# A change to a kernel

A Trainium2 kernel in raw Bass for eight cores. Each change is traced through the code before it is run; then its result is given, and at the end why.

## The inputs

From the reference program:

~~~python
kernel_name = 'mk_perceiver_d2_seqx_r8_d35dc0'
~~~

The reference program's inputs, by name, type and shape, before any split over the cores:

~~~text
x: float32 [4, 128, 128]
ctx_1024: float32 [4, 2048, 128]
mask_BxS2_bf1: bool [4, 2048]
L0_xattn_ln_x_g: float32 [128]
L0_xattn_ln_x_b: float32 [128]
L0_xattn_ln_l_g: float32 [128]
L0_xattn_ln_l_b: float32 [128]
L0_xattn_qn_g: float32 [64]
L0_xattn_kn_g: float32 [64]
L0_xattn_Wq: float32 [128, 1024]
L0_xattn_Wkv: float32 [128, 2048]
L0_xattn_Wout: float32 [1024, 128]
L0_xattn_bout: float32 [128]
L0_attn_Wq: float32 [128, 1024]
L0_attn_bq: float32 [1024]
L0_attn_Wk: float32 [128, 1024]
L0_attn_bk: float32 [1024]
L0_attn_Wv: float32 [128, 1024]
L0_attn_bv: float32 [1024]
L0_attn_Wo: float32 [1024, 128]
L0_attn_bo: float32 [128]
L0_attn_W1: float32 [128, 512]
L0_attn_b1: float32 [512]
L0_attn_W2: float32 [512, 128]
L0_attn_b2: float32 [128]
L0_attn_g1: float32 [128]
L0_attn_be1: float32 [128]
L0_attn_g2: float32 [128]
L0_attn_be2: float32 [128]
L0_ffn_Wqkv: float32 [6, 128, 3072]
L0_ffn_q_scale: float32 [6, 64]
L0_ffn_k_scale: float32 [6, 64]
L0_ffn_Wo: float32 [6, 1024, 128]
L0_ffn_ln_g: float32 [6, 128]
L0_ffn_ln_b: float32 [6, 128]
L0_ffn_W1: float32 [6, 128, 682]
L0_ffn_b1: float32 [6, 682]
L0_ffn_W2: float32 [6, 341, 128]
L0_ffn_b2: float32 [6, 128]
L1_xattn_Wq_c: float32 [128, 128]
L1_xattn_bq_c: float32 [128]
L1_xattn_Wk_s: float32 [128, 128]
L1_xattn_bk_s: float32 [128]
L1_xattn_Wv_s: float32 [128, 128]
L1_xattn_bv_s: float32 [128]
L1_xattn_Wq_s: float32 [128, 128]
L1_xattn_bq_s: float32 [128]
L1_xattn_Wk_c: float32 [128, 128]
L1_xattn_bk_c: float32 [128]
L1_xattn_Wv_c: float32 [128, 128]
L1_xattn_bv_c: float32 [128]
L1_xattn_Wg: float32 [128, 256]
L1_xattn_bg: float32 [128]
L1_attn_Wq: float32 [128, 128]
L1_attn_Wk: float32 [128, 128]
L1_attn_Wv: float32 [128, 128]
L1_attn_Wc: float32 [128, 128]
L1_attn_Ltri: float32 [16, 8, 8]
L1_ffn_router_w: float32 [8, 128]
L1_ffn_router_bias: float32 [8]
L1_ffn_sw1: float32 [128, 256]
L1_ffn_sw3: float32 [128, 256]
L1_ffn_sw2: float32 [256, 128]
L1_ffn_ew1: float32 [8, 128, 128]
L1_ffn_ew2: float32 [8, 128, 128]
~~~

## The kernel

This version passes the check below. Parts that the changes do not touch are left out, as marked.

~~~python
from contextlib import ExitStack
import concourse.bass as bass
import numpy as np
from concourse import mybir
from concourse.alu_op_type import AluOpType as ALU
F32 = mybir.dt.float32
BF16 = mybir.dt.bfloat16
F16 = mybir.dt.float16
U8 = mybir.dt.uint8
U32 = mybir.dt.uint32
ACT = mybir.ActivationFunctionType
AX = mybir.AxisListType
P = 128
# ... lines 14 to 16 left out
N = B * P
D = 128
H = 16
DH = 64
INNER = H * DH
PAIRS = INNER // P
CTX = 2048
# ... lines 24 to 28 left out
        self.eng, self.sem, self.done = eng, sem, 0
    def link(self, ins):
        ins.then_inc(self.sem, 1)
        self.done += 1
        self.eng.wait_ge(self.sem, self.done)
# ... lines 34 to 46 left out
    def sb(self, name, shape, dt=F32):
        return self.ctx.enter_context(self.nc.sbuf_tensor(f"{self.name}_{name}", shape, dt))
    def ps(self, name, shape, dt=F32):
        return self.ctx.enter_context(self.nc.psum_tensor(f"{self.name}_{name}", shape, dt))
    def sem(self, name):
        return self.nc.alloc_semaphore(f"{self.name}_{name}")
class Norm:
# ... lines 54 to 58 left out
    def vector(self, eng, own, src, dst, count, part=None):
        nc = self.nc
        first, end = part or (0, self.tiles)
        for t in range(first, end):
            last = nc.vector.bn_stats(self.stat[:, t, :], src[:, t, :])
        own.link(last)
        for t in range(first, end):
            last = nc.vector.bn_aggr(self.mv[:, t, :], self.stat[:, t, :])
        own.link(last)
        nc.vector.tensor_scalar(self.var[:, first:end], self.mv[:, first:end, 1], 1e-5, None, ALU.add).then_inc(self.var_ready, 1)
        eng.wait_ge(self.rstd_ready, count)
        for t in range(first, end):
            last = nc.vector.tensor_scalar(dst[:, t, :], src[:, t, :], self.mv[:, t, 0:1], self.rstd[:, t:t + 1],
                                           ALU.subtract, ALU.mult)
        return last
    def pool(self, eng, count, part=None):
        first, end = part or (0, self.tiles)
        eng.wait_ge(self.var_ready, count)
        self.nc.gpsimd.tensor_tensor(self.rstd[:, first:end], self.var[:, first:end], self.mhalf[:, 0:end - first], ALU.pow).then_inc(self.rstd_ready, 1)
# ... lines 78 to 94 left out
class TransformerWeights:
    FF = int(D * 4 * 2 / 3)
    FT = (FF + P - 1) // P
    LOADS, CONSTANTS = 8, 3
    def __init__(self, s):
# ... lines 100 to 102 left out
        self.tables, self.band, self.shift = s.sb("lt_tables", [P, 4, DH]), s.sb("lt_band", [P, P]), s.sb("lt_shift", [P, P])
# ... lines 104 to 107 left out
    def load_constants(self, sp, io):
        sp.dma_start(self.tables[:].rearrange("p a n -> p (a n)"), io["rotary"]).then_inc(self.const_in, 16)
        sp.dma_start(self.band[:], io["band"]).then_inc(self.const_in, 16)
        sp.dma_start(self.shift[:], io["shift"]).then_inc(self.const_in, 16)
# ... lines 112 to 131 left out
        self.before = s.sb("ca_before", [P, P])
# ... lines 133 to 160 left out
class ContextSide:
    def __init__(self, s):
        self.raw = s.sb("ctx_raw", [P, CT, D])
        self.k_T, self.q_T = s.sb("ctx_k_T", [P, CTX]), s.sb("ctx_q_T", [P, 2, P])
# ... lines 165 to 172 left out
def latent_cross_attention(nc, io, g):
    KT = CT + 1
    KEYS = KT * P
    NT = KT + 1
    LAG = 3
# ... lines 178 to 183 stand in the diff
    EARLY = 2
    GROUPS = [range(a, min(a + 4, KT)) for a in range(0, KT, 4)]
    NG = len(GROUPS)
# ... lines 187 to 192 stand in the diff
        w_kv = s.sb("w_kv", [P, 2 * INNER])
        w_out = s.sb("w_out", [P, PAIRS, D])
        cols = s.sb("cols", [P, 8])
# ... lines 196 to 206 left out
        xn_T = s.sb("xn_T", [P, KEYS])
        maskb = s.sb("maskb", [P, CTX], U8)
        pen = s.sb("pen", [P, KEYS])
        ss, root, inv, rn = (s.sb(n, [P, 2, H]) for n in ("ss", "root", "inv", "rn"))
        err = s.sb("err", [P, H])
        keys = s.sb("keys", [P, KT, PAIRS, P])
        queries = s.sb("queries", [P, PAIRS, P])
        keys_b = keys[:].bitcast(BF16).rearrange("p t c (k a) -> p t c k a", a=2)
        queries_b = queries[:].bitcast(BF16).rearrange("p c (k a) -> p c k a", a=2)
# ... lines 216 to 219 left out
        p_T = s.sb("p_T", [P, RING, 2, 2, BANK], F16)
        unused = w_q[:].bitcast(BF16)[:, 0:2 * BANK].rearrange("p (e n) -> p e n", e=2)
        sq = prob[:].rearrange("p r e n -> p (r e n)")[:, 0:2 * INNER].rearrange("p (a n) -> p a n", a=2)
# ... lines 223 to 230 stand in the diff
        x_halves = s.sb("x_halves", [P, KT, 2, D + 2], F16)
        flat_xn = xn_T[:]
        att_T = flat_xn[:, 0:INNER].rearrange("p (c q) -> p c q", q=P)
        bound, over = s.sb("bound", [P, 2, D + 1]), s.sb("over", [P, D])
        bounds = keys[:, 0, :, :].rearrange("p c k -> p (c k)")[:, 0:4 * (D + 1)].rearrange("p (a d) -> p a d", a=4)
# ... lines 236 to 238 left out
        bank = s.ps("bank", [P, 8, BANK])
# ... lines 240 to 246 left out
        pen_ready = s.sem("pen_ready")
        proj_ready, sq_ready, ss_ready, root_ready, inv_ready, rn_ready, kn_ready = (s.sem(n) for n in
            ("proj_ready", "sq_ready", "ss_ready", "root_ready", "inv_ready", "rn_ready", "kn_ready"))
# ... lines 250 to 257 stand in the diff
            ("summed", "rsum_ready", "o_even", "o_odd", "o_turned", "oT_ready", "v_ready", "att_ready"))
        latn_ready, latT_turned, latT_ready = s.sem("latn_ready"), s.sem("latT_turned"), s.sem("latT_ready")
        y_ready, x_ready = s.sem("y_ready"), s.sem("x_ready")
        mask_dram = io["mask_BxS2_bf1"]
        x_res, ident = g["x_res"], g["ident"]
        block = ctx.enter_context(nc.Block())
        def rough_banks(p, c):
            first = 2 * (c % 3) if p == 0 else 4
            return first, first + 1
        def sim_banks(u):
            return 2 * (u % 2), 2 * (u % 2) + 1
        def half(e):
            return slice(e * DH, (e + 1) * DH)
        def masked_until(p, c):
            return 2 * (p * NG + c + 1)
# ... lines 273 to 277 left out
        def _(sp):
            for c in range(4):
                tiles = slice(4 * c, 4 * c + 4)
                sp.dma_start(ctx_raw[:, tiles, :], context(slice(0, 1))[:, tiles, :]).then_inc(ctx_in[c], 16)
            sp.dma_start(w_q[:], io["L0_xattn_Wq"]).then_inc(w_q_in, 16)
            sp.dma_start(w_kv[:, 0:INNER], io["L0_xattn_Wkv"][:, 0:INNER]).then_inc(w_k_in, 16)
            for j, n in enumerate(("qn_g", "kn_g")):
                gain_in = io["L0_xattn_" + n]
                for half in range(2):
                    sp.dma_start(cols[half * DH:(half + 1) * DH, 5 + j:6 + j], gain_in.rearrange("(p a) -> p a", a=1)).then_inc(gains_in, 16)
                sp.dma_start(gain_rows[:, j, :], row(gain_in)).then_inc(gains_in, 16)
            sp.dma_start(maskb[:], mask(slice(0, 1))).then_inc(mask_in, 16)
            sp.dma_start(w_kv[:, INNER:], io["L0_xattn_Wkv"][:, INNER:]).then_inc(w_in, 16)
# ... lines 291 to 297 stand in the diff
        AFFINE_LOADS = 8
        @block.gpsimd
        def _(pool):
# ... lines 301 to 305 left out
                nc.gpsimd.tensor_tensor(xn[:, t, :], xn[:, t, :], own_rows[:, 1, :], ALU.add).then_inc(xn_ready, 1)
            nc.gpsimd.memset(pen[:, CTX:KEYS], 0.0)
            latent = slice(CT, CT + 1)
# ... lines 309 to 317 stand in the diff
                        k = (t - 1) % 2
                        pool.wait_ge(inv_ready, t)
                        own.link(nc.gpsimd.tensor_tensor(err[:], inv[:, k, :], inv[:, k, :], ALU.mult))
# ... lines 321 to 326 stand in the diff
                    if 2 <= t < CT + 2:
                        affine_tokens(t - 2)
                nc.gpsimd.tensor_tensor(xn[:, CT, :], lat[:, 0, :], over[:], ALU.mult).then_inc(xn_ready, 1)
# ... lines 330 to 333 left out
                for u in range(UNITS):
                    n = len(GROUPS[u % NG]) * P
# ... lines 336 to 339 left out
        def _(pe):
            def project(b, t):
                if t >= LAG:
                    pe.wait_ge(kn_ready, b * NT + (t - LAG + 1))
# ... lines 344 to 350 left out
                keys = xn_T[:, tile * P:(tile + 1) * P]
                for c in range(2):
                    w = w_q[:, c * BANK:(c + 1) * BANK] if t == 0 else w_kv[:, c * BANK:(c + 1) * BANK]
                    mm = nc.tensor.matmul(bank[:, 2 * (t % LAG) + c, :], keys, w, start=True, stop=True)
                mm.then_inc(proj_ready, 1)
            def turn(b, t):
                pe.wait_ge(kn_ready, b * NT + (t + 1))
                if t == 0:
                    pe.wait_ge(xnT_ready, 5)
                for half in range(2):
                    if t >= 1:
                        pe.wait_ge(kept, 2 * t - 1 + half)
                    for c in range(PAIRS // 2):
                        k = half * (PAIRS // 2) + c
                        mm = nc.tensor.transpose(bank[:, 6 + half, c * P:(c + 1) * P], kn[:, t % 2, k * P:(k + 1) * P], ident[:])
                    mm.then_inc(kn_turned, 1)
            def rough_score(p, c):
                tiles, n = slice(GROUPS[c][0], GROUPS[c][-1] + 1), len(GROUPS[c]) * P
                if p == 0:
                    pe.wait_ge(kept, 2 * (GROUPS[c][-1] + 2))
                    if c < 3:
                        pe.wait_ge(kn_ready, NT - LAG + 1 + c)
                    else:
                        pe.wait_ge(masked, masked_until(0, c - 3))
# ... lines 375 to 381 stand in the diff
                    mm = nc.tensor.matmul(bank[:, rough_banks(p, c)[e], 0:n].rearrange("p (t k) -> p t k", k=P), queries_b[half(e), p, :, 1],
                                          keys_b[half(e), tiles, p, :, 1], start=True, stop=True)
                mm.then_inc(rough_ready, 1)
            def turn_shift(p):
                pe.wait_ge(shift_ready, p + 1)
                nc.tensor.transpose(bank[:, 4, 0:P], shift[:], ident[:]).then_inc(shift_turned, 1)
# ... lines 388 to 407 stand in the diff
                if c >= 2:
                    pe.wait_ge(xnT_ready, c)
                for j in range(4):
                    mm = nc.tensor.transpose(bank[:, 6 + c % 2, j * P:(j + 1) * P], z[:, 4 * c + j, :], ident[:])
                mm.then_inc(zT_ready, 1)
            def gather(u):
                p, c = u // NG, u % NG
# ... lines 415 to 428 left out
            def turn_gathered(p):
                pe.wait_ge(o_even, p + 1)
                pe.wait_ge(o_odd, p + 1)
                if p + 2 < PAIRS:
                    pe.wait_ge(masked, masked_until(p + 2, NG - 1))
# ... lines 434 to 436 left out
            def value(p):
                pe.wait_ge(oT_ready, p + 1)
                for e in range(2):
                    h = 2 * p + e
                    mm = nc.tensor.matmul(bank[half(e), 5, 2 * P:3 * P], w_kv[:, INNER + h * DH:INNER + (h + 1) * DH], o_T[:, e, :],
                                          start=True, stop=True)
                mm.then_inc(v_ready, 1)
            def put_out(pairs):
                pe.wait_ge(att_ready, pairs[-1] + 1)
                for c in pairs:
                    mm = nc.tensor.matmul(bank[:, 3, 0:P], att_T[:, c, :], w_out[:, c, :], start=(c == 0), stop=(c == PAIRS - 1))
                if pairs[-1] == PAIRS - 1:
# ... lines 449 to 455 stand in the diff
                mm = nc.tensor.transpose(bank[:, 5, t * P:(t + 1) * P], lat_n[:, t, :], ident[:])
            mm.then_inc(latT_turned, 1)
            def batch(b):
                for t in range(EARLY, NT + LAG):
                    if t < NT:
# ... lines 461 to 471 stand in the diff
                    p, c = u // NG, u % NG
                    maxima = MAXIMA_AT.get(c, ()) if p + 1 < PAIRS else ()
                    score(p, c)
                    if maxima:
                        rough_score(p + 1, maxima[0])
# ... lines 477 to 484 left out
                    if len(maxima) > 1:
                        rough_score(p + 1, maxima[1])
# ... lines 487 to 492 left out
            for c in range(4):
                turn_context(c)
                stay_warm(WARM[c + 1])
# ... lines 496 to 499 left out
        def _(act):
# ... lines 501 to 506 left out
            def square(b, t):
                act.wait_ge(proj_ready, b * NT + (t + 1))
                if t >= 2:
                    act.wait_ge(ss_ready, b * NT + (t - 1))
                src = bank[:, 2 * (t % LAG):2 * (t % LAG) + 2, :].rearrange("p a n -> p (a n)")
                nc.scalar.activation(sq[:, t % 2, :], src, ACT.Square, scale=DH ** -0.5).then_inc(sq_ready, 1)
            def square_root(b, t):
                act.wait_ge(ss_ready, b * NT + (t + 1))
                nc.scalar.activation(root[:, t % 2, :], ss[:, t % 2, :], ACT.Sqrt).then_inc(root_ready, 1)
            def keep_turned(b, t):
                for h in range(2):
                    act.wait_ge(kn_turned, 2 * t + 1 + h)
                    four = slice(4 * h, 4 * h + 4)
                    if t == 0:
                        act.wait_ge(gain_ready, 1)
                        nc.scalar.activation(queries[:, four, :].rearrange("p c k -> p (c k)"), bank[:, 6 + h, :], ACT.Copy,
                                             scale=cols[:, 4:5]).then_inc(kept, 1)
                    else:
# ... lines 525 to 531 stand in the diff
                act.wait_ge(sim_ready, u + 1)
                if u >= RING:
                    act.wait_ge(low_even, u - RING + 1)
                    act.wait_ge(low_odd, u - RING + 1)
                nc.scalar.activation(prob[:, u % RING, :, 0:n], bank[:, first:first + 2, 0:n], ACT.Exp, bias=exp_bias, scale=unit).then_inc(exp_ready, 1)
            def keep_prob(u):
                n = len(GROUPS[u % NG]) * P
# ... lines 539 to 541 left out
                nc.scalar.copy(p_T[:, u % RING, 0, :, 0:n], prob[:, u % RING, :, 0:n]).then_inc(p_high, 1)
# ... lines 543 to 554 left out
            nc.scalar.copy(xn_T[:, CTX:KEYS], lat_T[:, 0, :]).then_inc(xnT_ready, 1)
# ... lines 556 to 559 left out
            def batch(b):
                for t in range(NT + LAG):
                    if t < NT:
                        square(b, t)
                    if 1 <= t <= NT:
                        square_root(b, t - 1)
                    if t == NT:
                        preload(ACT.Exp)
                    if t >= LAG:
                        keep_turned(b, t - LAG)
# ... lines 570 to 579 stand in the diff
                    exponent(u)
                    keep_prob(u)
                    if c == BEHIND - 1 and p > 0:
# ... lines 583 to 593 left out
        def _(dve):
            own = Chain(dve, dve_own)
            def statistics(src, tiles, at=0):
                for t in tiles:
                    last = nc.vector.bn_stats(stat[:, at + t, :], src[:, t, :])
                own.link(last)
                for t in tiles:
                    last = nc.vector.bn_aggr(mv[:, at + t, :], stat[:, at + t, :])
                own.link(last)
                every = slice(at + tiles[0], at + tiles[-1] + 1)
                nc.vector.tensor_scalar(ve[:, every], mv[:, every, 1], 1e-5, None, ALU.add).then_inc(var_ready, 1)
            def standardise(src, dst, tiles, rstd_count, signal=None, at=0):
                dve.wait_ge(rstd_ready, rstd_count)
                for t in tiles:
                    last = nc.vector.tensor_scalar(dst[:, t, :], src[:, t, :], mv[:, at + t, 0:1], rstd[:, at + t:at + t + 1],
                                                   ALU.subtract, ALU.mult)
                    if signal:
                        last.then_inc(signal, 1)
                return last
# ... lines 613 to 620 stand in the diff
            def normalise(b, t):
                dve.wait_ge(rn_ready, b * NT + (t + 1))
                if t >= 2:
                    dve.wait_ge(kn_turned, 2 * (t - 1))
                src = bank[:, 2 * (t % LAG):2 * (t % LAG) + 2, :].rearrange("p a (h e) -> p (a h) e", e=DH)
                nc.vector.tensor_tensor(kn[:, t % 2, :].rearrange("p (h e) -> p h e", e=DH), src,
                                        rn[:, t % 2, :].unsqueeze(2).to_broadcast([P, H, DH]), ALU.mult).then_inc(kn_ready, 1)
            def weigh_gains():
                dve.wait_ge(gains_in, 16 * GAIN_LOADS)
                own.link(nc.vector.tensor_tensor(gain_rows[:, 0, :], gain_rows[:, 0, :], gain_rows[:, 1, :], ALU.mult))
                nc.vector.tensor_reduce(gain[:, 2:3], gain_rows[:, 0, :], AX.X, ALU.max)
                own.link(nc.vector.tensor_reduce(gain[:, 3:4], gain_rows[:, 0, :], AX.X, ALU.min, negate=True))
# ... lines 633 to 640 left out
            def mask_part(p, c):
                lo, n = c * BANK, len(GROUPS[c]) * P
                dve.wait_ge(rough_ready, p * NG + c + 1)
                for e in range(2):
                    if p + c > 0:
                        dve.wait_ge(masked, masked_until(p, c) - 3 + e)
                    nc.vector.tensor_tensor_reduce(out=unused[:, e, 0:n], in0=bank[:, rough_banks(p, c)[e], 0:n], in1=pen[:, lo:lo + n], scale=1.0,
                                                   scalar=-3e38, op0=ALU.add, op1=ALU.max, accum_out=mx[:, e, c:c + 1]).then_inc(masked, 1)
            def row_max(p):
                dve.wait_ge(masked, masked_until(p, NG - 1))
                if p == 0:
# ... lines 652 to 658 stand in the diff
                nc.vector.tensor_tensor(p_T[:, u % RING, 1, 0, 0:n], prob[:, u % RING, 0, 0:n], p_T[:, u % RING, 0, 0, 0:n],
                                        ALU.subtract).then_inc(low_even, 1)
            def normalise_gathered(p):
                dve.wait_ge(summed, NG * (p + 1))
# ... lines 663 to 670 left out
            def affine():
                dve.wait_ge(affine_in, 16 * AFFINE_LOADS)
                own.link(nc.vector.tensor_tensor(lat[:], lat_n[:], rows[:, 2:3, :].to_broadcast([P, B, D]), ALU.mult))
                nc.vector.tensor_tensor(lat[:], lat[:], rows[:, 3:4, :].to_broadcast([P, B, D]), ALU.add)
            def bound_tokens():
# ... lines 676 to 681 left out
                nc.vector.tensor_tensor(own_rows[:], rows[:, 0:2, :], over[:].unsqueeze(1).to_broadcast([P, 2, D]), ALU.mult).then_inc(over_ready, 1)
# ... lines 683 to 687 left out
            def attention(b):
                for t in range(NT + LAG):
                    if 2 <= t <= NT + 1:
                        normalise(b, t - 2)
                    if 1 <= t <= NT:
                        invert(b, t - 1)
                    if t == 2:
                        dve.wait_ge(mask_in, 16)
                        nc.vector.tensor_scalar(pen[:, 0:CTX].rearrange("a (t p) -> a t p", p=P), maskb[:].rearrange("a (p t) -> a t p", p=P),
# ... lines 697 to 704 stand in the diff
                    p, c = u // NG, u % NG
                    if c == 0 and p > 1:
                        attend(p - 2)
                    if p + 1 < PAIRS:
                        for k in MAXIMA_AT.get(c, ()):
                            mask_part(p + 1, k)
# ... lines 711 to 723 left out
            statistics(x_res, range(B), at=CT)
            measure(0)
            own.link(standardise(x_res, lat, range(B), 1, at=CT))
            statistics(lat, range(B), at=CT)
            measure(1)
            standardise(lat, lat_n, range(B), 3, at=CT).then_inc(latn_ready, 1)
# ... lines 730 to 740 left out
def linear_attention(nc, io, g):
# ... lines 742 to 744 left out
    PH = PAIRS // HALVES
    GROUPS = [range(0, 3), range(3, 6), range(6, PAIRS)]
    K_BANK, V_BANK, Q_BANK, SUM_BANK, MEET_BANK, TURN_BANK = 0, 2, 4, 0, 3, 6
    WARM = (8, 4, 4)
    WO_BANK, XT_BANK, F_BANK, Y_BANK, WARM_BANK = 0, 1, 2, 6, 7
    with ExitStack() as ctx:
# ... lines 751 to 765 left out
        bank = s.ps("bank", [P, 8, BANK])
# ... lines 767 to 775 left out
        x_res, ident = g["x_res"], g["ident"]
        block = ctx.enter_context(nc.Block())
        def part(i):
            return slice(i * BANK, (i + 1) * BANK)
# ... lines 780 to 782 left out
        def kept(n, e):
# ... lines 784 to 799 left out
        def _(pe):
            def stay_warm(n):
                for _ in range(n):
                    nc.tensor.matmul(bank[:, WARM_BANK, 0:P], ident[:], ident[:], start=True, stop=True)
            stay_warm(WARM[0])
# ... lines 805 to 825 left out
            stay_warm(WARM[1])
# ... lines 827 to 846 left out
            stay_warm(WARM[2])
# ... lines 848 to 857 left out
        def _(act):
# ... lines 859 to 863 left out
            nc.scalar.copy(src_T[:], bank[:, K_BANK, 0:P]).then_inc(srcT_ready, 1)
# ... lines 865 to 868 left out
            for i in range(HALVES):
                act.wait_ge(q_proj, i + 1)
                for c in range(PH):
                    p = i * PH + c
                    last = nc.scalar.activation(q_neg[:, p, :], bank[:, Q_BANK + i, c * P:(c + 1) * P], ACT.Relu, bias=col_nq[:, p:p + 1], scale=-1.0)
                mark = own.mark(last)
                for c in range(PH):
                    p = i * PH + c
                    last = nc.scalar.activation(q_pos[:, p, :], bank[:, Q_BANK + i, c * P:(c + 1) * P], ACT.Relu, bias=w.col_q[:, p:p + 1])
                last.then_inc(qpos_ready, 1)
                own.until(mark)
                half = slice(i * PH, (i + 1) * PH)
                nc.scalar.activation(q_exp[:, half, :], q_neg[:, half, :], ACT.Exp, scale=-1.0).then_inc(qexp_ready, 1)
            act.wait_ge(ones_ready, 1)
            for n in range(len(GROUPS)):
                act.wait_ge(kv_made, n + 1)
                nc.scalar.copy(kept(n, 1), sums(n, 1)).then_inc(kv_second, 1)
            nc.scalar.activation(warm[:], ident[:, 0:1], ACT.Gelu)
            act.wait_ge(o_turned, 1)
            nc.scalar.copy(o_T[:, 0:PH, :].rearrange("p c q -> p (c q)"), bank[:, TURN_BANK, :]).then_inc(oT_first, 1)
            act.wait_ge(x1_turned, 1)
            nc.scalar.copy(x1_T[:], bank[:, XT_BANK, 0:P]).then_inc(x1T_ready, 1)
# ... lines 891 to 894 left out
        def _(dve):
# ... lines 896 to 914 left out
            for i in range(HALVES):
                dve.wait_ge(qpos_ready, i + 1)
                dve.wait_ge(qexp_ready, i + 1)
                half = slice(i * PH, (i + 1) * PH)
                nc.vector.tensor_tensor(q_phi[:, half, :], q_pos[:, half, :], q_exp[:, half, :], ALU.add).then_inc(qphi_ready, 1)
            dve.wait_ge(ones_ready, 1)
            for n in range(len(GROUPS)):
                dve.wait_ge(kv_made, n + 1)
                nc.vector.tensor_copy(kept(n, 0), sums(n, 0)).then_inc(kv_first, 1)
            for n, pairs in enumerate(GROUPS):
# ... lines 925 to 930 left out
                nc.vector.tensor_tensor(o_tok[:, pairs[0] * P:(pairs[0] + m) * P].rearrange("p (h n) -> p h n", n=DH), num[:, :, 0:DH],
                                        den[:, heads].unsqueeze(2).to_broadcast([P, 2 * m, DH]), ALU.mult).then_inc(o_ready, 1)
# ... lines 933 to 946 left out
def local_transformer(nc, io, g):
# ... lines 948 to 950 left out
    FF = int(D * 4 * 2 / 3)
# ... lines 952 to 955 left out
    GROUPS = 2
    PG = PAIRS // GROUPS
    UNITS = 2 * GROUPS
    WG = PG * P
    STEPS = 2 * GROUPS
    KEYS, QUERIES = (0, 2), (1, 3)
# ... lines 962 to 965 left out
    OUT_BANK, OUT_TURN_BANK = ((0, 1), (2, 3)), (5, 6)
# ... lines 967 to 969 left out
    with ExitStack() as ctx:
# ... lines 971 to 973 left out
        tables, band, shift = w.tables, w.band, w.shift
# ... lines 975 to 986 left out
        mx = s.sb("mx", [P, UNITS, PG])
# ... lines 988 to 992 left out
        bank = s.ps("bank", [P, 8, BANK])
        small = [bank[:, SMALL_BANK[grp], 0:8 * HG].rearrange("p (a s h) -> p a s h", a=4, h=HG) for grp in range(GROUPS)]
        (dve_own, pool_own, zeros_ready, bf_ready, rot_ready, xc_ready, xT_made, xsT_ready, proj_ready, sq_ready, raw_ready,
         ss_ready, root_ready, rn_ready, key_ready, query_ready, v_made, v_ready) = (s.sem(n) for n in (
# ... lines 997 to 1005 left out
        x_res, ident = g["x_res"], g["ident"]
# ... lines 1007 to 1019 left out
        def _(pool):
# ... lines 1021 to 1031 left out
            for layer in range(LAYERS):
# ... lines 1033 to 1035 left out
                def make_keys(grp):
# ... lines 1037 to 1047 left out
                    nc.gpsimd.tensor_tensor(x, x, rn[:, m, :].unsqueeze(2).to_broadcast(heads), ALU.mult).then_inc(key_ready, 1)
# ... lines 1049 to 1054 left out
        def _(pe):
# ... lines 1056 to 1062 left out
            for layer in range(LAYERS):
# ... lines 1064 to 1067 left out
                def project(m):
                    first = (m % 2 == 0) * INNER + m // 2 * WG
                    nc.tensor.matmul(bank[:, m, :], xs_T[:], w_qkv[:, u, first:first + WG], start=True, stop=True).then_inc(proj_ready, 1)
                def stay_warm(n, at):
                    for i in range(n):
                        nc.tensor.matmul(bank[:, at, :], ident_b[:], band_b[:].unsqueeze(1).to_broadcast([P, PG, P]), start=True, stop=True)
# ... lines 1074 to 1091 left out
                def score(grp):
# ... lines 1093 to 1098 left out
                    for i in range(PG):
                        for e in range(2):
                            half = slice(e * DH, (e + 1) * DH)
# ... lines 1102 to 1187 left out
                for c in range(FT):
                    for lin, to in enumerate((GATE_BANK, LIN_BANK)):
                        first = (1 - lin) * FF + c * P
# ... lines 1191 to 1206 left out
        def _(act):
# ... lines 1208 to 1210 left out
            for layer in range(LAYERS):
# ... lines 1212 to 1218 left out
                def keep_raw(grp):
                    nc.scalar.copy(raw[:, grp, :], bank[:, KEYS[grp], :]).then_inc(raw_ready, 1)
                def square_root(grp):
                    wait(ss_ready, GROUPS, grp + 1)
                    nc.scalar.activation(root[:, 2 * grp:2 * grp + 2, :], small[grp][:, 0], ACT.Sqrt).then_inc(root_ready, 1)
                def keep_keys(grp):
                    wait(key_turned, GROUPS, grp + 1)
                    nc.scalar.copy(k_T[:, pairs(grp), :].rearrange("p c n -> p (c n)"), bank[:, STEP_TURN_BANK[0], :]).then_inc(kT_ready, 1)
                def keep_queries(grp):
                    wait(query_turned, GROUPS, grp + 1)
                    nc.scalar.copy(q_T[:, pairs(grp), :].rearrange("p c n -> p (c n)"), bank[:, STEP_TURN_BANK[1], :]).then_inc(qT_ready, 1)
# ... lines 1230 to 1232 left out
                def keep_prob(j):
                    wait(prob_turned, UNITS, j + 1)
                    nc.scalar.copy(p_T[:, j].rearrange("p c n -> p (c n)"), bank[:, PROB_BANK[j], :]).then_inc(pT_ready, 1)
                def keep_out(grp):
                    wait(out_turned, GROUPS, grp + 1)
                    nc.scalar.copy(o_T[:, pairs(grp), 1:1 + P], bank[:, OUT_TURN_BANK[grp], :].rearrange("p (c n) -> p c n", n=P)).then_inc(oT_ready, 1)
                def keep_values(grp):
                    wait(v_made, GROUPS, grp + 1)
                    nc.scalar.copy(v[:, grp * HG:(grp + 1) * HG, 0:DH], bank[:, V_BANK[grp], :].rearrange("p (h e) -> p h e", e=DH)).then_inc(v_ready, 1)
                wait(xT_made, 1, 1)
                nc.scalar.copy(xs_T[HALF:P, 1:P], bank[HALF:P, XT_BANK, 0:P - 1]).then_inc(xsT_ready, 1)
# ... lines 1244 to 1251 left out
                if beside:
                    act.wait_ge(side_turned, layer + 1)
                    n = len(CONTEXT_TILES[layer]) * P
                    nc.scalar.copy(ctx_T[:, 0:n], bank[:, SIDE_TURN_BANK, 0:n]).then_inc(sideT_ready, 1)
# ... lines 1256 to 1288 left out
        def _(dve):
# ... lines 1290 to 1295 left out
            for layer in range(LAYERS):
# ... lines 1297 to 1303 left out
                def bound_squares(grp, summed):
                    own.until(summed)
                    ss = small[grp][:, 0]
                    nc.vector.tensor_scalar(ss, ss, 1e-24, None, ALU.max).then_inc(ss_ready, 1)
                def rope_and_root(grp):
                    m, two = QUERIES[grp], slice(2 * grp, 2 * grp + 2)
                    heads = [P, HG, DH]
                    ss, norm_of, err, rn_q = (small[grp][:, k] for k in range(4))
# ... lines 1312 to 1336 left out
                    nc.vector.tensor_tensor(x, x, rn_q[:, 1, :].unsqueeze(2).to_broadcast(heads), ALU.mult).then_inc(query_ready, 1)
                def maximum(j):
                    wait(sim_ready, GROUPS, j // 2 + 1)
                    nc.vector.tensor_reduce(mx[:, j, :], bank[:, SCORE_BANK[j], :].rearrange("p (c n) -> p c n", n=P), AX.X, ALU.max).then_inc(max_ready, 1)
                    wait(max_ready, UNITS, j + 1)
                    nc.vector.tensor_tensor(prob[:, j, :].rearrange("p (c n) -> p c n", n=P), bank[:, SCORE_BANK[j], :].rearrange("p (c n) -> p c n", n=P),
                                            mx[:, j, :].unsqueeze(2).to_broadcast([P, PG, P]), ALU.subtract).then_inc(less_ready, 1)
# ... lines 1344 to 1346 left out
                def keep_out(j):
                    grp, e = j // 2, j % 2
                    half = bank[:, OUT_BANK[grp][e], 0:PG * (DH + 1)].rearrange("p (i d) -> p i d", d=DH + 1)
                    wait(pv_ready, UNITS, j + 1)
                    nc.vector.reciprocal(rsum[:, grp, e], half[:, :, DH]).then_inc(rsum_ready, 1)
                    wait(rsum_ready, UNITS, j + 1)
                    nc.vector.tensor_tensor(out[:, grp, :].rearrange("p (i e d) -> p e i d", e=2, d=DH)[:, e], half[:, :, 0:DH],
                                            rsum[:, grp, e].unsqueeze(2).to_broadcast([P, PG, DH]), ALU.mult).then_inc(out_ready, 1)
# ... lines 1355 to 1386 left out
def two_way_attention(nc, io, g):
# ... lines 1388 to 1390 left out
    with ExitStack() as ctx:
# ... lines 1392 to 1400 left out
        top, bias, psumr, rsum = (s.sb(n, [P, B]) for n in ("top", "bias", "psumr", "rsum"))
# ... lines 1402 to 1406 left out
        bank = s.ps("bank", [P, 8, BANK])
# ... lines 1408 to 1416 left out
        x_res, ident = g["x_res"], g["ident"]
# ... lines 1418 to 1422 left out
        def _(pe):
            def stay_warm(n):
                for _ in range(n):
                    nc.tensor.matmul(bank[:, WARM_BANK, 0:P], ident[:], ident[:], start=True, stop=True)
# ... lines 1427 to 1495 left out
        def _(act):
# ... lines 1497 to 1500 left out
            def keep_prob(c):
                act.wait_ge(p_turned, c + 1)
                nc.scalar.copy(p_T[:, 4 * c:4 * c + 4, :].rearrange("p t q -> p (t q)"), bank[:, c % 2, :]).then_inc(pT_ready, 1)
            def keep_context(b):
                act.wait_ge(c_ready, b + 1)
                nc.scalar.copy(c_T[:, b, :], bank[:, 2, 0:P]).then_inc(cT_ready, 1)
            act.wait_ge(char_turned, 1)
            nc.scalar.copy(char_T[:].rearrange("p b n -> p (b n)"), bank[:, 4, 0:N]).then_inc(charT_ready, 1)
# ... lines 1509 to 1523 left out
            nc.scalar.copy(p2_T[:].rearrange("p b e q -> p (b e q)"), bank[:, 6:8, :].rearrange("p a n -> p (a n)")[:, 0:2 * N]).then_inc(p2T_ready, 1)
            for e in range(2):
                act.wait_ge(both_turned, e + 1)
                nc.scalar.copy(both_T[:, :, e, :], bank[:, 4 + e, 0:N].rearrange("p (b n) -> p b n", b=B)).then_inc(bothT_ready, 1)
# ... lines 1528 to 1530 left out
        def _(dve):
# ... lines 1532 to 1540 left out
            for c in range(CK):
                dve.wait_ge(sc_ready, c + 1)
                last = nc.vector.tensor_reduce(tops[:, c:c + 1], bank[:, 4 + c, :], AX.X, ALU.max)
            own.link(last)
            own.link(nc.vector.tensor_reduce(top[:], tops[:], AX.X, ALU.max))
            nc.vector.tensor_scalar(bias[:], top[:], -SCALE, None, ALU.mult).then_inc(max_ready, 1)
# ... lines 1547 to 1550 left out
            nc.vector.tensor_tensor(prob2[:].rearrange("p b e n -> p (b e) n"), small,
                                    top2[:].rearrange("p b e -> p (b e)").unsqueeze(2).to_broadcast(per_row), ALU.subtract).then_inc(sub2_ready, 1)
# ... lines 1553 to 1564 left out
            nc.vector.tensor_tensor(both[:, :, 0, :], both[:, :, 0, :], rows[:, 0:1, :].to_broadcast([P, B, D]), ALU.add).then_inc(both_ready, 1)
# ... lines 1566 to 1580 left out
def causal_linear_attention(nc, io, g):
# ... lines 1582 to 1584 left out
    XT_BANK, Q_BANK, K_BANK, V_BANK, SUM_BANK, L_BANK, OUT_BANK, WARM_BANK = 0, 1, 2, 3, 4, 6, 7, 7
    WARM = (3, 4)
    with ExitStack() as ctx:
# ... lines 1588 to 1590 left out
        l_raw, l_mask, before = late.l_raw, late.l_mask, late.before
# ... lines 1592 to 1596 left out
        bank = s.ps("bank", [P, 8, BANK])
# ... lines 1598 to 1601 left out
        x_res, ident = g["x_res"], g["ident"]
# ... lines 1603 to 1610 left out
        def _(pe):
            def stay_warm(n):
                for _ in range(n):
                    nc.tensor.matmul(bank[:, WARM_BANK, 0:P], ident[:], ident[:], start=True, stop=True)
# ... lines 1615 to 1653 left out
        def _(dve):
# ... lines 1655 to 1663 left out
            for i in range(HALVES):
# ... lines 1665 to 1667 left out
                last = nc.vector.tensor_reduce(of_half(y[:], i), met[:, i], AX.X, ALU.add)
# ... lines 1669 to 1671 left out
def mixture_of_experts(nc, io, g):
# ... lines 1673 to 1678 left out
    with ExitStack() as ctx:
# ... lines 1680 to 1688 left out
        den, big, half = (s.sb(n, [P, B, 1]) for n in ("den", "big", "half"))
# ... lines 1690 to 1692 left out
        bank = s.ps("bank", [P, 8, BANK])
# ... lines 1694 to 1697 left out
        x_res, ident = g["x_res"], g["ident"]
# ... lines 1699 to 1703 left out
        def _(pe):
            def stay_warm(n):
                for _ in range(n):
                    nc.tensor.matmul(bank[:, WARM_BANK, 0:P], ident[:], ident[:], start=True, stop=True)
# ... lines 1708 to 1752 left out
        def _(dve):
# ... lines 1754 to 1757 left out
            for b in range(B):
                last = nc.vector.max(out=best[:, b, :], in_=sel[:, b, :])
            own.link(last)
            for b in range(B):
                last = nc.vector.max_index(out=idx[:, b, :], in_max=best[:, b, :], in_values=sel[:, b, :])
            indexed = own.mark(last)
            dve.wait_ge(silu_ready, 1)
            first = own.mark(nc.vector.tensor_tensor(silu[:, 0, :], bank[:, 2, 0:N], silu[:, 0, :], ALU.mult))
# ... lines 1766 to 1836 left out
def shape_constants():
    f = np.float32
    half = np.arange(0, DH, 2, dtype=f)
# ... lines 1840 to 1885 left out
        own = {f"in_{n}_dram": np.ascontiguousarray(arrays[f"in_{n}_dram"][b:b + 1]) for n in SPLIT}
# ... lines 1887 to 1892 left out
~~~

## The check

Each version is built for the chip and then run in the instruction-level simulator with its race detector on. The run must end, and the outputs must be finite and agree with the reference within bounds. A version can fail by a data race, a semaphore race, a deadlock, NaN or inf, wrong values, a read of memory that it has not written, or a refusal by the build. The simulator fills memory that was never written with NaN and refuses most reads of bytes that still belong to an earlier tile.

## Change 1, to the kernel above

~~~diff
--- before.py
+++ after.py
@@ -178,6 +178,7 @@
     RING = 3
     BEHIND = 2
     WARM = (24, 1, 2, 2, 0)
+    WARM_TOP = 14
     NORM_MAX = 12.0
     TOP_PROB = 2.0 ** 15
     MARGIN = 1.25
@@ -187,6 +188,8 @@
     UNITS = PAIRS * NG
     MAXIMA_AT = {0: (0, 1), 1: (2,), 2: (3, 4)}
     OUT_AT, TOP_AT = NG - 2, NG - 1
+    TABLE_AT = 8
+    TERMS = 1 + 4
     with ExitStack() as ctx:
         s = Stage(nc, ctx, "xa")
         w_q = s.sb("w_q", [P, INNER])
@@ -223,8 +226,9 @@
         kn = p_T[:].rearrange("p r a e n -> p (r a e n)").bitcast(F32)[:, 0:2 * INNER].rearrange("p (a n) -> p a n", a=2)
         mx = s.sb("mx", [P, 2, NG])
         shift = s.sb("shift", [P, P])
-        shift_T = s.sb("shift_T", [P, 2, P], BF16)
-        mask_T = s.sb("mask_T", [P, KEYS], BF16)
+        shift_T = s.sb("shift_T", [P, 2, 4, P], BF16)
+        mask_rows = s.sb("mask_rows", [P, NG, P])
+        mask_T = s.sb("mask_T", [P, NG, P], BF16)
         rsum = s.sb("rsum", [P, 2])
         o = s.sb("o", [P, 2, D])
         o_T = s.sb("o_T", [P, 2, P])
@@ -250,8 +254,9 @@
         kn_turned, kept = s.sem("kn_turned"), s.sem("kept")
         gain_ready = s.sem("gain_ready")
         over_ready, x_high, x_halved = s.sem("over_ready"), s.sem("x_high"), s.sem("x_halved")
-        rough_ready, masked, shift_set, shift_ready, shift_turned, shiftT_ready, mask_row = (s.sem(n) for n in
-            ("rough_ready", "masked", "shift_set", "shift_ready", "shift_turned", "shiftT_ready", "mask_row"))
+        rough_ready, masked, shift_set, shift_ready, shift_turned, shiftT_ready, mask_in_rows, mask_set = (s.sem(n) for n in
+            ("rough_ready", "masked", "shift_set", "shift_ready", "shift_turned", "shiftT_ready", "mask_in_rows", "mask_set"))
+        sums_ready = s.sem("sums_ready")
         sim_ready, exp_ready, p_high, low_even, low_odd = (s.sem(n) for n in
             ("sim_ready", "exp_ready", "p_high", "low_even", "low_odd"))
         summed, rsum_ready, o_even, o_odd, o_turned, oT_ready, v_ready, att_ready = (s.sem(n) for n in
@@ -291,7 +296,12 @@
             sp.dma_start(w_out[:], io["L0_xattn_Wout"].rearrange("(c p) n -> p c n", p=P)).then_inc(w_in, 16)
             sp.dma_start(rows[:, 4, :], row(io["L0_xattn_bout"])).then_inc(w_in, 16)
             side.load(sp, io)
-            sp.wait_ge(kept, 2)
+            sp.wait_ge(pen_ready, 1)
+            sp.wait_ge(shift_set, 3)
+            for e in range(2):
+                first = e * DH + 1
+                sp.dma_start(mask_rows[first:first + 4, 0:4, :], pen[0:1, 0:CTX].rearrange("a (c j p) -> (a j) c p", c=4, j=4)).then_inc(mask_in_rows, 16)
+                sp.dma_start(mask_rows[first:first + 1, 4, :], pen[0:1, CTX:KEYS]).then_inc(mask_in_rows, 16)
             g["linear"].load(sp, io)
         W_LOADS = 3
         GAIN_LOADS = 6
@@ -309,9 +319,13 @@
             for n, tiles in enumerate((latent, slice(0, 4), latent, slice(4, 8), slice(8, 12), slice(12, 16))):
                 pool.wait_ge(var_ready, n + 1)
                 power(rstd[:, tiles], ve[:, tiles], g["mhalf"][:, 0:tiles.stop - tiles.start]).then_inc(rstd_ready, 1)
-            own.link(nc.gpsimd.memset(shift[:], 0.0))
-            nc.gpsimd.memset(shift[:].rearrange("q (e a) -> q e a", e=2)[:, :, 0:1], 1.0).then_inc(shift_set, 1)
-            nc.gpsimd.memset(mask_T[:], 1.0).then_inc(shift_set, 1)
+            nc.gpsimd.memset(shift[:], 0.0).then_inc(shift_set, 1)
+            for e in range(2):
+                tile_of = ident[half(e), e * DH + 1:e * DH + 5].unsqueeze(2).to_broadcast([DH, 4, P])
+                for k in range(2):
+                    last = nc.gpsimd.tensor_copy(shift_T[half(e), k, :, :], tile_of)
+            last.then_inc(shift_set, 1)
+            nc.gpsimd.memset(mask_rows[:], 1.0).then_inc(shift_set, 1)
             for b in range(B):
                 for t in range(NT + 1):
                     if t >= 1:
@@ -321,6 +335,12 @@
                         own.link(nc.gpsimd.tensor_tensor(err[:], err[:], ss[:, k, :], ALU.mult))
                         own.link(nc.gpsimd.tensor_scalar(err[:], err[:], -0.5, 1.5, ALU.mult, ALU.add))
                         nc.gpsimd.tensor_tensor(rn[:, k, :], inv[:, k, :], err[:], ALU.mult).then_inc(rn_ready, 1)
+                    if t < NT:
+                        pool.wait_ge(sums_ready, t + 1)
+                        nc.gpsimd.tensor_scalar(ss[:, t % 2, :], ss[:, t % 2, :], 1e-16, None, ALU.max).then_inc(ss_ready, 1)
+                    if t == TABLE_AT:
+                        pool.wait_ge(mask_in_rows, 16 * 4)
+                        nc.gpsimd.tensor_copy(mask_T[:], mask_rows[:]).then_inc(mask_set, 1)
                     if t == 2:
                         pool.wait_ge(zT_ready, 4)
                         pool.wait_ge(over_ready, 1)
@@ -375,7 +395,7 @@
                 elif c > 0:
                     pe.wait_ge(masked, masked_until(p, c - 1))
                 else:
-                    pe.wait_ge(shiftT_ready, p)
+                    pe.wait_ge(shiftT_ready, 2 * p)
                     if p >= 3:
                         pe.wait_ge(att_ready, p - 2)
                 for e in range(2):
@@ -388,20 +408,21 @@
             def score(p, c):
                 u = p * NG + c
                 if c == 0:
-                    pe.wait_ge(shiftT_ready, p + 1)
+                    pe.wait_ge(shiftT_ready, 2 * (p + 1))
                     if p == 0:
-                        pe.wait_ge(mask_row, 2)
+                        pe.wait_ge(mask_set, 1)
                         pe.wait_ge(masked, masked_until(0, NG - 1))
                 if u >= 2:
                     pe.wait_ge(exp_ready, u - 1)
+                n = len(GROUPS[c])
+                for e in range(2):
+                    terms = slice(e * DH, e * DH + TERMS)
+                    nc.tensor.matmul(bank[:, sim_banks(u)[e], 0:n * P].rearrange("k (j q) -> k j q", q=P), mask_T[terms, c, :],
+                                     shift_T[terms, p % 2, 0:n, :], start=True, stop=False)
                 for j, t in enumerate(GROUPS[c]):
                     for e in range(2):
-                        nc.tensor.matmul(bank[:, sim_banks(u)[e], j * P:(j + 1) * P], keys[half(e), t, p, :], queries[half(e), p, :],
-                                         start=True, stop=False)
-                    for e in range(2):
-                        rows_of = slice(e * DH, e * DH + 2)
-                        mm = nc.tensor.matmul(bank[:, sim_banks(u)[e], j * P:(j + 1) * P], mask_T[rows_of, t * P:(t + 1) * P],
-                                              shift_T[rows_of, p % 2, :], start=False, stop=True)
+                        mm = nc.tensor.matmul(bank[:, sim_banks(u)[e], j * P:(j + 1) * P], keys[half(e), t, p, :], queries[half(e), p, :],
+                                              start=False, stop=(j == n - 1))
                 mm.then_inc(sim_ready, 1)
             def turn_context(c):
                 pe.wait_ge(z_ready, 4 * c + 4)
@@ -449,7 +470,7 @@
                     mm.then_inc(y_ready, 1)
             def stay_warm(n):
                 for _ in range(n):
-                    nc.tensor.matmul(bank[:, 4, 0:P], ident[:], ident[:], start=True, stop=True)
+                    nc.tensor.matmul(bank[:, 7, 0:P], ident[:], ident[:], start=True, stop=True)
             stay_warm(WARM[0])
             pe.wait_ge(latn_ready, 1)
             for t in range(B):
@@ -461,11 +482,11 @@
                         project(b, t)
                     if t >= LAG:
                         turn(b, t - LAG)
-                    if t == NT + 1:
-                        rough_score(0, 0)
-                        rough_score(0, 1)
+                    if t >= NT and t - NT < 2:
+                        rough_score(0, t - NT)
                 for c in range(2, NG):
                     rough_score(0, c)
+                stay_warm(WARM_TOP)
                 turn_shift(0)
                 pe.wait_ge(w_in, 16 * W_LOADS)
                 for u in range(UNITS):
@@ -525,7 +546,11 @@
                         nc.scalar.copy(keys[:, t - 1, four, :].rearrange("p c k -> p (c k)"), bank[:, 6 + h, :]).then_inc(kept, 1)
             def keep_shift(p):
                 act.wait_ge(shift_turned, p + 1)
-                nc.scalar.copy(shift_T[:, p % 2, :], bank[:, 4, 0:P]).then_inc(shiftT_ready, 1)
+                if p == 0:
+                    act.wait_ge(shift_set, 2)
+                for e in range(2):
+                    top = slice(e * DH, e * DH + 1)
+                    nc.scalar.copy(shift_T[top, p % 2, :, :], bank[top, 4, 0:P].unsqueeze(1).to_broadcast([1, 4, P])).then_inc(shiftT_ready, 1)
             def exponent(u):
                 n = len(GROUPS[u % NG]) * P
                 first = sim_banks(u)[0]
@@ -570,10 +595,6 @@
                 act.wait_ge(xn_ready, CT + 1)
                 act.wait_ge(proj_ready, NT)
                 nc.scalar.copy(x_halves[:, :, 0, 0:D], xn[:]).then_inc(x_high, 1)
-                act.wait_ge(shift_set, 2)
-                act.wait_ge(pen_ready, 1)
-                for e in range(2):
-                    nc.scalar.copy(mask_T[e * DH:e * DH + 1, :], pen[e * DH:e * DH + 1, :]).then_inc(mask_row, 1)
                 keep_shift(0)
                 for u in range(UNITS):
                     p, c = u // NG, u % NG
@@ -613,8 +634,7 @@
             def reduce(b, t):
                 dve.wait_ge(sq_ready, t + 1)
                 head = sq[:, t % 2, :].rearrange("p (h e) -> p h e", e=DH)
-                own.link(nc.vector.tensor_reduce(ss[:, t % 2, :], head, AX.X, ALU.add))
-                nc.vector.tensor_scalar(ss[:, t % 2, :], ss[:, t % 2, :], 1e-16, None, ALU.max).then_inc(ss_ready, 1)
+                nc.vector.tensor_reduce(ss[:, t % 2, :], head, AX.X, ALU.add).then_inc(sums_ready, 1)
             def invert(b, t):
                 dve.wait_ge(root_ready, b * NT + (t + 1))
                 nc.vector.reciprocal(inv[:, t % 2, :], root[:, t % 2, :]).then_inc(inv_ready, 1)
@@ -652,7 +672,7 @@
                     dve.wait_ge(shift_set, 1)
                 else:
                     dve.wait_ge(shift_turned, p)
-                nc.vector.tensor_reduce(shift[:].rearrange("q (e a) -> q e a", e=2)[:, :, 1], mx[:], AX.X, ALU.max, negate=True).then_inc(shift_ready, 1)
+                nc.vector.tensor_reduce(shift[:].rearrange("q (e a) -> q e a", e=2)[:, :, 0], mx[:], AX.X, ALU.max, negate=True).then_inc(shift_ready, 1)
             def keep_low(u):
                 n = len(GROUPS[u % NG]) * P
                 dve.wait_ge(p_high, u + 1)
@@ -697,8 +717,10 @@
                                                 1.0, BIG, ALU.subtract, ALU.mult).then_inc(pen_ready, 1)
                     if t < NT:
                         reduce(b, t)
-                dve.wait_ge(pen_ready, b + 1)
-                for c in range(NG):
+                    elif t - NT < 2:
+                        dve.wait_ge(pen_ready, 1)
+                        mask_part(0, t - NT)
+                for c in range(2, NG):
                     mask_part(0, c)
                 row_max(0)
                 for u in range(UNITS):
~~~

### Trace

**Step 1, hunks in order.**
1. `WARM_TOP = 14`, a count of warm-up matmuls.
2. `TABLE_AT = 8`, `TERMS = 5`.
3. `shift_T` becomes [P,2,4,P]; `mask_rows` [P,5,P] fp32 is new; `mask_T` becomes [P,5,P] bf16.
4. Semaphores: `mask_row` goes; `mask_in_rows`, `mask_set`, `sums_ready` come.
5. SP drops `wait_ge(kept, 2)`, waits on `pen_ready` and `shift_set`, and issues four SBUF-to-SBUF loads of `pen` into `mask_rows`.
6. Pool setup writes `shift`, `shift_T`, `mask_rows`; `shift_set` reaches 3.
7. Pool takes over the max on `ss` and copies `mask_rows` to `mask_T` at t = 8.
8. `rough_score` waits `shiftT_ready` 2p.
9. `score` puts the mask and shift terms first, opening the bank.
10. `stay_warm` moves from bank 4 to bank 7.
11. `rough_score(0, 0)` and `(0, 1)` move to t = 18 and 19; `stay_warm(WARM_TOP)` is added.
12. `keep_shift` makes two one-row copies.
13. ACT loses the `mask_T` copies.
14. DVE `reduce` loses its max.
15. `row_max` writes column 0 of each half.
16. `mask_part(0, 0)` and `(0, 1)` move into the DVE loop.

**Step 2, SP loads and the table.** Does the count meet 64? Two values of e with two DMAs each give 4 × 16 = 64, and `pool.wait_ge(mask_in_rows, 16 * 4)` wants 64. Can it deadlock? `pen_ready` comes from DVE at t = 2, `shift_set` 3 from Pool before its loop, and Pool waits at t = 8. No cycle appears. `mask_rows[:]` is filled with 1.0 and signalled before the DMAs, so no unwritten byte is read. The tail of `pen` is memset by Pool ahead of the `shift_set` increments, and partition 0 is served by one core in order.

The source `pen[0:1, 0:CTX].rearrange("a (c j p) -> (a j) c p", ...)` has a leading dimension of four steps of 128 elements inside partition 0. The Trainium skill says the DGE takes the partition of an SBUF side from dim 0, and warns about later dims that step partitions; it does not say what becomes of a leading dim that steps less than a row. This stays a modest risk of refusal.

**Step 3, contents of the terms.** For e = 1, `tile_of` is ident[64:128, 65:69], so partition 65 + j is one at j only. Row 64 is overwritten by `keep_shift`. `mask_T` row 64 is one, rows 65 to 68 are the four mask tiles. Contraction over 64..68 gives shift plus pen of tile j. For c = 4, n = 1: only partition 65 is selected, whose row holds `pen[0:1, CTX:KEYS]`; rows 66 to 68 are multiplied by zero. The values agree with the old sum. `row_max` now fills columns 0 and 64 of `shift`, which transpose to partitions 0 and 64, the rows `keep_shift` copies.

**Step 4, accumulation in `score`.** The opening matmul has start=True over n × 128 columns, at most 512, one bank. Every key matmul follows with start=False on covered columns, so each adds. Even and odd heads use different banks. The first use waits on `mask_set`, `shiftT_ready` 2 and `masked` 10, so banks 0 to 5 have been read out.

**Step 5, `ss` across Pool and DVE.** Could Pool and DVE wait on each other? Trip t = 0: DVE reduces tile 0, `sums_ready` 1, Pool's max gives `ss_ready` 1, ACT's root gives `root_ready` 1, DVE at t = 1 inverts. Pool at t = 1 waits `inv_ready` 1, which DVE sets before its second reduce. At t = 17 the same holds, and at t = 18 Pool no longer waits on `sums_ready`. Reuse of `ss` at t = 2: DVE first runs `normalise(b, 0)`, waiting `rn_ready` 1, which follows Pool's read of slot 0. That closes it.

**Step 6, moved rough scores.** At PE t = 18, `kept` 10 and `kn_ready` 16 are waited, and banks 0 and 1 last held tile 15. At t = 19, banks 2 and 3 held tile 16, and `kn_ready` 17 is waited. DVE normalises tile 16 at its t = 18 before `mask_part(0, 0)`, so PE's `turn(16)` is not starved. `mask_part` writes `unused`, an alias of `w_q`, read by `project` only at t = 0, long before. These moves hold.

**Step 7, `stay_warm` in bank 7.** At the new place after the rough scores, `rough_score(0, 4)` has waited `kept` 2 × (16 + 2) = 36, the whole count, so bank 7 has been emptied of turned keys. That call closes.

The other calls share the same body: `nc.tensor.matmul(bank[:, 7, 0:P], ident[:], ident[:], start=True, stop=True)`. With `WARM = (24, 1, 2, 2, 0)` the loop is `turn_context(c)` then `stay_warm(WARM[c + 1])`. The transposes go to `bank[:, 6 + c % 2, j * P:(j + 1) * P]`.
- c = 0: bank 6 is written, then one warm matmul in bank 7. No clash.
- c = 1: bank 7, columns 0 to 511, is written; `mm.then_inc(zT_ready, 1)` makes 2. Then `stay_warm(WARM[2])` issues two matmuls into bank 7, columns 0 to 127.
- c = 2: waits `xnT_ready` 2, transposes into bank 6, then two more matmuls in bank 7.
- c = 3: bank 7 again, followed by WARM[4] = 0.

Is anything between the c = 1 transposes and the two warm matmuls? `stay_warm` contains no wait, and nothing stands between the calls. The consumer of the turned tiles needs `zT_ready` 2, which fires before those matmuls complete. Its lines are left out, but no reader can have finished with bank 7 before PE goes on, since PE waits for none. The first `xnT_ready` wait comes at c = 2, after the overwrite.

So PE's writes to bank 7 and the evacuating read are unordered. By the Trainium skill's PSUM page, a TensorE write and another engine's access in the same bank and quadrant collide, and all four quadrants are touched. The bytes overlap too: columns 0 to 127 of group 1 would become the identity. In the old text the warm matmuls sat in bank 4, away from banks 6 and 7.

**Step 8, the remainder.** `keep_shift` increments twice per pair, matching `2 * p` and `2 * (p + 1)`; `shift_set` 2 precedes its first write, after Pool's selectors. Dropping `wait_ge(kept, 2)` ahead of `g["linear"].load` could matter only if that load aliases something; its buffers are left out. Pool's new operands are all in SBUF.

**Step 9, weighing.** The arithmetic of the mask table, the accumulation and the semaphore counts hold. The warm-up matmuls in bank 7 directly after `turn_context(1)` are unordered with the copy out of that bank on every schedule, and the conflict comes early. Wrong values would follow from the same place, but the race is met first. A refusal of the `pen` source pattern is the lesser alternative. The forecast is a data race on PSUM bank 7.

Verdict before the run: it fails with a data race (chance of passing: 8 in 100).

### Result

The version was refused by the build.

~~~text
AssertionError: Cannot rearrange SBTensorHandle or PSumTensorHandle across different partitions
  line 1912, in kernel: perceiver(nc, io, out)
  line 1846, in perceiver: latent_cross_attention(nc, io, g)
  line 282, in latent_cross_attention: @block.sync
  line 303, in _: sp.dma_start(mask_rows[first:first + 4, 0:4, :], pen[0:1, 0:CTX].rearrange("a (c j p) -> (a j) c p", c=4, j=4)).then_inc(mask_in_rows, 16)
~~~

## Trying a fix

The build refuses to rearrange an SBUF tensor across partitions. The printed line is the load of `mask_rows`, whose source pattern "a (c j p) -> (a j) c p" merges the partition axis `a` of `pen[0:1, 0:CTX]` with `j`, a step of 128 elements along that partition. The four `j` are meant to reach four destination partitions, so the repair can leave `a` alone and move each `j` by its own DMA: "a (c j p) -> a j c p", indexed at `j`. Each `e` then issues 4 + 1 loads, so Pool must wait for 16 * 10, not 16 * 4. Step 7 names a second fault hidden behind the refusal: two warm matmuls in bank 7 directly after `turn_context(1)`. The bank becomes an argument: 4 by default, as in the passing kernel, and 7 only for the new `WARM_TOP` call.

~~~diff
--- before.py
+++ after.py
@@ -301,5 +301,7 @@
             for e in range(2):
                 first = e * DH + 1
-                sp.dma_start(mask_rows[first:first + 4, 0:4, :], pen[0:1, 0:CTX].rearrange("a (c j p) -> (a j) c p", c=4, j=4)).then_inc(mask_in_rows, 16)
+                for j in range(4):
+                    sp.dma_start(mask_rows[first + j:first + j + 1, 0:4, :],
+                                 pen[0:1, 0:CTX].rearrange("a (c j p) -> a j c p", c=4, j=4)[:, j]).then_inc(mask_in_rows, 16)
                 sp.dma_start(mask_rows[first:first + 1, 4, :], pen[0:1, CTX:KEYS]).then_inc(mask_in_rows, 16)
             g["linear"].load(sp, io)
@@ -340,5 +342,5 @@
                         nc.gpsimd.tensor_scalar(ss[:, t % 2, :], ss[:, t % 2, :], 1e-16, None, ALU.max).then_inc(ss_ready, 1)
                     if t == TABLE_AT:
-                        pool.wait_ge(mask_in_rows, 16 * 4)
+                        pool.wait_ge(mask_in_rows, 16 * 10)
                         nc.gpsimd.tensor_copy(mask_T[:], mask_rows[:]).then_inc(mask_set, 1)
                     if t == 2:
@@ -469,7 +471,7 @@
                 if pairs[-1] == PAIRS - 1:
                     mm.then_inc(y_ready, 1)
-            def stay_warm(n):
+            def stay_warm(n, at=4):
                 for _ in range(n):
-                    nc.tensor.matmul(bank[:, 7, 0:P], ident[:], ident[:], start=True, stop=True)
+                    nc.tensor.matmul(bank[:, at, 0:P], ident[:], ident[:], start=True, stop=True)
             stay_warm(WARM[0])
             pe.wait_ge(latn_ready, 1)
@@ -487,5 +489,5 @@
                 for c in range(2, NG):
                     rough_score(0, c)
-                stay_warm(WARM_TOP)
+                stay_warm(WARM_TOP, 7)
                 turn_shift(0)
                 pe.wait_ge(w_in, 16 * W_LOADS)
~~~

Source and destination of each new load are both [1, 4, 128], with the partition axis untouched, and ten loads give the 160 that Pool waits for. The early warm matmuls return to bank 4; the late ones use bank 7 after `kept` has reached 36. The remaining risk is a fault in code that the build had not reached, such as the four-tile opening matmul, Pool's broadcast copies or aliasing in the left-out `load`. The printed waits make a pass more likely than not. Chance of passing: 77 in 100.

The patched version failed with a data race.

~~~text
RaceCondition: Serialization hazard (Pool instruction with Q7 core 4 reading SBUF partitions 64-79 then Pool instruction with Q7 core 0 reading SBUF partitions 64-79): the earlier instruction is Pool instruction #13 and engine Pool is only synchronized with Pool instructions through #11 when the current instruction issues; two Q7 cores both reading, or both writing, the same 16 SBUF partitions at the same time can corrupt data and hang the Pool engine (seen on trn2 hardware). Make the Pool engine wait for the earlier instruction's completion before it issues the current one.
Earlier instruction:
I-135 :  PL TensorTensor wait:S[xa_var_ready]>=6 out=[dt.float32@xa_rstd_set+12:[[17, 128], [1, 4]]] in=[dt.float32@xa_ve_set+12:[[17, 128], [1, 4]], dt.float32@g_mhalf_set:[[64, 128], [1, 4]]] op=AluOpType.pow  update:S[xa_rstd_ready]++1
Current instruction:
[cut]
~~~

### A second try, on top of the first

The first try holds as far as this run shows: the refusal is gone and another fault shows. The detector pairs Pool instruction #13, the `pow` of tiles 12 to 15 over 128 partitions, with a cut current instruction in which Q7 core 0 reads partitions 64-79. That one is likely the `tensor_copy` from `tile_of` at `e` = 1, the next printed Pool operand to start at partition 64. Cores are counted from the operand's start, so core 0 serves partitions that core 4 served before, and Pool had waited only through #11. The memset of `shift` makes the same overlap in writes, and so does the memset of `mask_rows` after the copies. Waiting for `shift_set` 1 before the copies and 2 after them closes all three; a wait only before them would leave the last.

~~~diff
--- before.py
+++ after.py
@@ -323,4 +323,5 @@
                 power(rstd[:, tiles], ve[:, tiles], g["mhalf"][:, 0:tiles.stop - tiles.start]).then_inc(rstd_ready, 1)
             nc.gpsimd.memset(shift[:], 0.0).then_inc(shift_set, 1)
+            pool.wait_ge(shift_set, 1)
             for e in range(2):
                 tile_of = ident[half(e), e * DH + 1:e * DH + 5].unsqueeze(2).to_broadcast([DH, 4, P])
@@ -328,4 +329,5 @@
                     last = nc.gpsimd.tensor_copy(shift_T[half(e), k, :, :], tile_of)
             last.then_inc(shift_set, 1)
+            pool.wait_ge(shift_set, 2)
             nc.gpsimd.memset(mask_rows[:], 1.0).then_inc(shift_set, 1)
             for b in range(B):
~~~

Both waits count increments that Pool itself issues just before them, so neither can deadlock, and each comes after every earlier Pool instruction. The totals of `shift_set` stay 1, 2 and 3 for DVE, ACT and SP. The copies at `e` = 0 and `e` = 1 use the same cores on different partitions. Later printed Pool work in the loop starts at partition 0. What remains is a fault further on, in the DMA ordering, the opening matmul or the left-out lines. Chance of passing: 79 in 100.

The patched version passed the check.

The last run confirms that the ten loads build and that the two waits close the Pool hazard; the patched version was not run on a chip. The patch cures both. The current instruction of the race report was cut, so that it is a copy at `e` = 1 is read from the printed code. Only those copies put other cores on the partitions, so the first wait could stand after the copies at `e` = 0. No run tested the return of the early warm matmuls to bank 4 alone.

## Why change 1 failed

The builder rejects a merge of a raw SBUF tensor's (an `SBTensorHandle`'s) partition dim with a free one, even at size 1. The Trainium skill's SBUF page carries the same principle for compute operands, and its DMA page for queues: partitions come from dim 0 alone. Before the change ACT copied whole rows of `pen` to `mask_T` in their own partitions, and no view had to move a tile to another one.

The second fault has another rule. In a Pool compute instruction the Q7 cores are counted from the operand's start partition, and consecutive Pool instructions do not hold the cores back from each other. Two Pool instructions that start at different partitions, with no wait between them for the earlier one's completion, can therefore put two cores on the same 16 partitions; where both read, or both write, those partitions, Pool needs a wait for the earlier one's completion or an explicit drain. Before the change the printed Pool setup operands all started at partition 0, so each core kept its own partitions. The hazard is real on trn2.

On a chip. The build refuses this version, so no program exists and nothing reaches a chip.

The trace in hindsight. Step 2 went wrong on the refusal. It quoted the pattern, saw the leading dim step inside partition 0, and left it as "a modest risk of refusal". The group `(a j)` was the evidence. A refusal also comes before any race, since the check builds a version before it simulates it; step 9 ranked it the other way.

Step 8 missed the fault that the refusal hid. It asked of Pool's new operands only whether they are in SBUF, and not at which partition they start; step 3 had already printed ident[64:128, 65:69] as a source.

Step 7's finding rests on the code alone: two warm matmuls in `bank[:, 7, 0:P]` follow `turn_context(1)` with no wait between; the copy out of bank 7 is in lines left out. No run met that fault, as the first stopped in the build and both patched versions use bank 4 there.

To carry over. When a raw SBUF or PSUM tensor is rearranged, check that the partition dim is never grouped with a free dim, even at size 1; one SBUF row can be spread over several partitions with a DMA per destination row, as in the repair. Settle such a build rule before ranking any race. For each new Pool instruction, compare its start partition with those of the Pool instructions that may still be running beside it, and wait for completion where different cores would serve the same partitions.
